# A change to a kernel

A Trainium2 kernel in raw Bass. Each change is traced through the code before it is run; then its result is given, and at the end why.

## The inputs

From the reference program:

~~~python
kernel_name = 'mk_adj_resnorm_d2_adj_r2_5be5c9'
~~~

The reference program's inputs, by name, type and shape:

~~~text
x: float32 [16, 512, 384]
adj: float32 [16, 512, 512]
L0_gnn_Wq: float32 [384, 384]
L0_gnn_bq: float32 [384]
L0_gnn_Wk: float32 [384, 384]
L0_gnn_bk: float32 [384]
L0_gnn_Wv: float32 [384, 384]
L0_gnn_bv: float32 [384]
L0_gnn_beta: float32 []
L1_gnn_W_left: float32 [2, 384, 384]
L1_gnn_W_right: float32 [2, 384, 384]
L1_gnn_W_lin: float32 [2, 384, 384]
L1_gnn_b_lin: float32 [2, 384]
L1_gnn_ln_a: float32 [2, 384]
L1_gnn_ln_b: float32 [2, 384]
~~~

## The kernel

This version passes the check below. Parts that the changes do not touch are left out, as marked.

~~~python
from contextlib import ExitStack
import concourse.bass as bass
from concourse import mybir
from concourse.alu_op_type import AluOpType as ALU
F32 = mybir.dt.float32
F32R = mybir.dt.float32r
ACT = mybir.ActivationFunctionType
NB, N, D, H = 16, 512, 384, 12
HD = D // H
P = 128
NT = N // P
DC = D // P
HG = P // HD
NEG = 9.0e15
BIG = 3.0e38
def wait(eng, sem, value):
    if isinstance(value, int) and value <= 0:
        return
    eng.wait_ge(sem, value)
def settle(eng, i, passed):
    if not isinstance(i, int):
        eng.sem_inc(passed, 1)
class Shared:
    def __init__(self, nc, ctx):
        def sb(name, shape, dt=F32):
            return ctx.enter_context(nc.sbuf_tensor(name, shape, dt))
        def sem(name):
            return ctx.enter_context(nc.semaphore(name))
        self.weights = [sb(f"weights{n}", [P, 2, DC, D], F32R) for n in range(3)]
        self.ident = sb("ident", [P, P])
        self.x_raw = sb("x_raw", [P, NT * D])
        self.y = sb("y", [P, NT, D])
        self.aT0 = sb("aT0", [P, NT, N])
        self.up0 = [sb(f"up0_{t}", [P, N - t * P]) for t in range(NT)]
        self.tri_low = sb("tri_low", [P, P])
        self.tri_up = sb("tri_up", [P, P])
        self.pick_low = sb("pick_low", [P, P], mybir.dt.uint32)
        self.diag_t = sb("diag_t", [P, P])
        with ExitStack() as early:
            def over(name, shape, dt=F32):
                return early.enter_context(nc.sbuf_tensor(name, shape, dt))
            stages = [over(f"w_stage{n}", [P, DC, D]) for n in range(2)]
            over("beside_stages", [P, 2 * DC * (N - D)])
            self.bias0 = over("bias0", [P, NT, N])
            self.q_part = [over(f"q_part{s}", [P, N], F32R) for s in range(2)]
            self.k_part = [over(f"k_part{s}", [P, N], F32R) for s in range(2)]
            self.v0 = over("v_sb0", [P, NT, D])
            self.bias_t = over("bias_t", [P, N])
        self.xs = sb("xs", [P, 2, DC, N], F32R)
        self.m_left = sb("m_left", [P, 2, DC, N], F32R)
        self.m_right = sb("m_right", [P, 2, DC, N], F32R)
# ... lines 52 to 54 left out
        self.p_done, self.p_hi, self.p_lo = sem("p_done"), sem("p_hi"), sem("p_lo")
        self.xin_loaded, self.a_loaded0, self.diag_step = sem("xin_loaded"), sem("a_loaded0"), sem("diag_step")
        self.masks_ready, self.x1_stored = sem("masks_ready"), sem("x1_stored")
def build_diagonal(nc, pool, shared, aT, up, t, done):
    wait(pool, shared.diag_step, done)
    nc.gpsimd.tensor_tensor(shared.diag_t[:, :], aT[:, t, t * P:(t + 1) * P], shared.tri_low[:, :],
                            ALU.mult).then_inc(shared.diag_step, 1)
    nc.gpsimd.tensor_tensor(up[t][:, 0:P], up[t][:, 0:P], shared.tri_up[:, :],
                            ALU.mult).then_inc(shared.diag_step, 1)
    wait(pool, shared.diag_step, done + 2)
    nc.gpsimd.tensor_tensor(up[t][:, 0:P], up[t][:, 0:P], shared.diag_t[:, :],
                            ALU.add).then_inc(shared.diag_step, 1)
def make_identity(nc, pool, ident, sem):
    pool.memset(ident[:, :], 0.0).then_inc(sem, 1)
    pool.wait_ge(sem, 1)
    pool.affine_select(out=ident[:, :], in_=ident[:, :], compare_op=ALU.not_equal, fill=1.0, base=0,
                       pattern=[[-1, P]], channel_multiplier=1).then_inc(sem, 1)
def phase_a(nc, shared, x, xT, adj, Wq, bq, Wk, bk, Wv, bv, beta, first_weights, adjT, x1_dram):
    SLOTS = 6
    SUBS = HG * NT
    TILES = SLOTS * SUBS
    RING = 8
    ITERS = NB // 2
    PASSES = ((0, 0), (0, 1), (1, 0))
    SCALE = -1.0 / float(HD) ** 0.5
    PE_Q, PE_K, PE_O = (3, 4, 6), (7, 8, 10), 10
    PE_V_EVEN, PE_V_ODD = (0, 0, 1), (13, 14, 15)
    ACT_Q, ACT_O, ACT_K, ACT_X = 7, 7, 11, (11, 12, 13)
    DVE_V_EVEN, DVE_INVERT, DVE_Q, DVE_O, DVE_K = 4, 4, 8, 10, 13
    DVE_MOMENTS = (7, 9, 13, 15)
    ACT_WEIGHTS, PE_FEATURES, ACT_FEATURES, DVE_FEATURES = (8, 10, 12), (3, 7, 11), (5, 9, 13), (6, 10, 14)
    with ExitStack() as ctx:
        def sb(name, shape, dt=F32):
            return ctx.enter_context(nc.sbuf_tensor(name, shape, dt))
        def ps(name, shape):
            return ctx.enter_context(nc.psum_tensor(name, shape, F32))
        def sem(name):
            return ctx.enter_context(nc.semaphore(name))
# ... lines 93 to 123 left out
        ps_w = [ps(f"ps_w{r}", [P, N]) for r in range(2)]
# ... lines 125 to 142 left out
        def groups(i, k):
            return i * SLOTS + k
        def graphs(i, k):
            return i * 2 + k // 3
        def tiles(i, k, t):
            return i * TILES + k * SUBS + t
        def before(i, k):
            return (i, k - 1) if k else (i - 1, SLOTS - 1)
        def is_first(i, k):
            return isinstance(i, int) and i == 0 and k == 0
        def has_group(i, k, ahead):
            return not (isinstance(i, int) and i * SLOTS + k + ahead >= NB * 3)
        def has_graph(i, k, ahead):
            return not (isinstance(i, int) and i * 2 + k // 3 + ahead >= NB)
        def in_last(i):
            return isinstance(i, int) and i == ITERS - 1
        def tile_before(i, k, t):
            return (i, k, t - HG) if t >= HG else (*before(i, k), t + SUBS - HG)
        def run(eng, body):
            body(0)
            with eng.Fori(1, ITERS - 1) as i:
                body(i)
            body(ITERS - 1)
        block = ctx.enter_context(nc.Block())
        STACK_DMAS = 3 * HG * 16
        @block.sync
        def _(sp):
            def settle_sp(value):
                settle(sp, value, passed_sp)
            def load_xT(b):
                sp.dma_start(xT_f[:, :, :], xT[b].rearrange("(c p) n -> p c n", p=P)).then_inc(xT_loaded, 16)
            def load_adj(b, u):
                sp.dma_start(bias[u][:, :, :], adj[b].rearrange("(t p) n -> p t n", p=P)).then_inc(adj_loaded[u], 16)
            def load_x(b):
                sp.dma_start(x_nat[:, :, :], x[b].rearrange("(t p) d -> p t d", p=P)).then_inc(xn_loaded, 16)
            def store_x1(b):
                wait(sp, x1_ready, b + 1)
                settle_sp(b + 1)
                sp.dma_start(x1_dram[b].rearrange("(t p) d -> p t d", p=P), y[:, :, :]).then_inc(x1_stored, 16)
# ... lines 182 to 197 left out
            def load_phase_b():
                sp.wait_ge(k_done, NB * 3)
                sp.wait_ge(pv_done, (NB - 1) * 3 * NT)
                for n, src in enumerate(first_weights):
                    sp.dma_start(shared.stages[n], src.rearrange("(c p) o -> p c o", p=P)).then_inc(w_staged[n], 16)
                sp.wait_ge(x_lo, NB * DC)
                sp.wait_ge(x1_stored, (NB - 2) * 16)
                sp.dma_start(shared.x_raw[:, :].rearrange("p (t d) -> p t d", d=D),
                             x1_dram[0].rearrange("(t p) d -> p t d", p=P)).then_inc(shared.xin_loaded, 16)
                sp.dma_start(shared.aT0[:, :, :], adjT[0].rearrange("(t p) n -> p t n", p=P)).then_inc(shared.a_loaded0, 16)
                for t in range(NT):
                    sp.dma_start(shared.up0[t][:, :], adj[0][t * P:(t + 1) * P, t * P:N]).then_inc(shared.a_loaded0, 16)
# ... lines 210 to 247 left out
        def _(pe):
            def project_qk(i, k, ahead, w, out, part):
                c = (k + ahead) % 3
                s, t = PASSES[part]
                for h in range(DC):
                    last = nc.tensor.matmul(out[:, :], w[:, s, h, c * P:(c + 1) * P], xTs[:, t, h, :],
                                            start=(part == 0 and h == 0), stop=(part == 2 and h == DC - 1))
                return last
            def project_v(n, part):
                s, t = PASSES[part]
                for h in range(DC):
                    last = nc.tensor.matmul(ps_w[1 - n % 2][:, 0:D], xTs[:, s, h, n * P:(n + 1) * P],
                                            wv[:, t, h, :], start=(part == 0 and h == 0),
                                            stop=(part == 2 and h == DC - 1))
                if part == 2:
                    last.then_inc(v_done, 1)
            def scores(i, k, t):
                n, j = divmod(t, HG)
                if t == 0:
                    wait(pe, q_stacked, (groups(i, k) + 1) * STACK_DMAS)
                    wait(pe, k_stacked, (groups(i, k) + 1) * STACK_DMAS)
                wait(pe, masked, tiles(i, k, t) - 2)
                nc.tensor.matmul(ps_s[(k * SUBS + t) % 3][:, :], q_stack[k % 3][:, j, n * P:(n + 1) * P],
                                 k_stack[k % 3][:, j, :], start=True, stop=True).then_inc(s_done, 1)
            def transpose_p(i, k, t):
                wait(pe, exp_done, tiles(i, k, t) + 1)
                wait(pe, pt_odd if t % 2 else pt_even, i * (TILES // 2) + k * (SUBS // 2) + t // 2)
                for m in range(NT):
                    last = nc.tensor.transpose(ps_t[t % 2][:, m * P:(m + 1) * P],
                                               sm[:, t % RING, m * P:(m + 1) * P], ident[:, :])
                last.then_inc(t_done, 1)
# ... lines 279 to 292 left out
            def transpose_o(i, k):
                wait(pe, o_out, groups(i, k) + 1)
                for n in range(NT):
                    last = nc.tensor.transpose(ps_w[0][:, n * P:(n + 1) * P], oT[:, n * P:(n + 1) * P],
                                               ident[:, :])
                last.then_inc(ot_done, 1)
# ... lines 299 to 344 left out
            def features(c):
                if c == 0:
                    pe.wait_ge(shared.xin_loaded, 16)
                    pe.wait_ge(k_lo, NB * 3)
                else:
                    pe.wait_ge(shared.p_lo, c)
                for n in range(NT):
                    last = nc.tensor.transpose(ps_w[1][:, n * P:(n + 1) * P],
                                               shared.x_raw[:, n * D + c * P:n * D + (c + 1) * P], ident[:, :])
                last.then_inc(shared.p_done, 1)
            def side(r):
                m, c = divmod(r - DC, DC)
                if c == 0:
                    pe.wait_ge(shared.w_split[m], 4)
                if r == DC + 1:
                    pe.wait_ge(normed, NB * 3)
                pe.wait_ge(shared.p_lo, max(DC, r - 1))
                n_mm = 0
                for s, t in ((0, 0), (1, 0), (0, 1)):
                    for h in range(DC):
                        n_mm += 1
                        last = nc.tensor.matmul(ps_w[r % 2][:, :], shared.weights[m][:, s, h, c * P:(c + 1) * P],
                                                xTs[:, t, h, :], start=(n_mm == 1), stop=(n_mm == 9))
                last.then_inc(shared.p_done, 1)
            def weights_split(done, part):
                pe.wait_ge(done, 2 if part == 2 else 1)
            def first_qk(n):
                for part in range(3):
# ... lines 373 to 387 left out
            for n in range(NT):
                pe.wait_ge((k_lo, q_lo, v_out, v_out)[n], max(1, n - 1))
                for part in range(3):
                    project_v(n, part)
            pe.wait_ge(v_out, 4)
            first_qk(1)
            def body(i):
                for k in range(SLOTS):
                    for t in range(SUBS):
                        scores(i, k, t)
                        if t >= HG or not is_first(i, k):
                            transpose_p(*tile_before(i, k, t))
                        share(i, k, t)
                        if in_last(i) and k == SLOTS - 1 and t in PE_FEATURES:
                            features(PE_FEATURES.index(t))
# ... lines 403 to 413 left out
        def _(act):
            def split_x(b, c):
                if c == 0:
                    wait(act, xT_loaded, b * 16 + 16)
                nc.scalar.copy(xTs[:, 0, c, :], xT_f[:, c, :]).then_inc(x_hi, 1)
            def part_hi(i, k, ahead, src, done, col, part, stacked, out):
                c = (k + ahead) % 3
                n = groups(i, k) + ahead
                wait(act, done, n + 1)
                wait(act, stacked, n * STACK_DMAS)
                nc.scalar.activation(part[0][:, :], src[:, :], ACT.Identity, bias=col[:, c:c + 1]).then_inc(out, 1)
            def exps(i, k, t):
                n, j = divmod(t, HG)
                wait(act, masked, tiles(i, k, t) + 1)
                tile = sm[:, t % RING, :]
                nc.scalar.activation(tile, tile, ACT.Exp, bias=least[:, t % RING:t % RING + 1], scale=-1.0,
                                     accum_out=sums[k % 2][:, n, j:j + 1]).then_inc(exp_done, 1)
            def copy_pT(i, k, t):
                n, j = divmod(t, HG)
                wait(act, t_done, tiles(i, k, t) + 1)
                wait(act, pv_done, groups(i, k) * NT + n - 1)
                nc.scalar.copy(pT[n % 2][:, j, :, :],
                               ps_t[1][:, :].rearrange("p (m q) -> p m q", m=NT)).then_inc(pt_odd, 1)
            def copy_o(i, k):
                wait(act, pv_done, (groups(i, k) + 1) * NT)
                wait(act, ot_done, groups(i, k))
                nc.scalar.copy(oT[:, :], ps_o[:, :]).then_inc(o_out, 1)
            def weights_hi(n, w, stage, scale, done, nth=0):
                wait(act, w_staged[n], 16 + nth * 16)
                nc.scalar.activation(w[:, 0, :, :], stage, ACT.Copy, scale=scale).then_inc(done, 1)
            def features_hi(c):
                act.wait_ge(shared.p_done, c + 1)
                if c == 0:
                    act.wait_ge(wq_split, 4)
                    act.wait_ge(wk_split, 4)
                nc.scalar.copy(xTs[:, 0, c, :], ps_w[1][:, :]).then_inc(shared.p_hi, 1)
            def side_hi(r):
                m, c = divmod(r - DC, DC)
                act.wait_ge(shared.p_done, r + 1)
                nc.scalar.copy((shared.m_left, shared.m_right)[m][:, 0, c, :], ps_w[r % 2][:, :]).then_inc(shared.p_hi, 1)
            for c in range(DC):
                split_x(0, c)
# ... lines 456 to 496 left out
        def _(dve):
            def weights_lo(w, stage, scale, done):
                wait(dve, done, 1)
                nc.vector.scalar_tensor_tensor(w[:, 1, :, :], stage, scale, w[:, 0, :, :].bitcast(F32),
                                               ALU.mult, ALU.subtract).then_inc(done, 1)
            def part_lo(i, k, ahead, src, hi, col, part, stacked, out):
                c = (k + ahead) % 3
                n = groups(i, k) + ahead
                wait(dve, hi, n + 1)
                wait(dve, stacked, n * STACK_DMAS)
                nc.vector.scalar_tensor_tensor(part[1][:, :], src[:, :], col[:, c:c + 1], part[0][:, :].bitcast(F32),
                                               ALU.add, ALU.subtract).then_inc(out, 1)
            def mask(i, k, t):
                wait(dve, s_done, tiles(i, k, t) + 1)
                wait(dve, t_done, tiles(i, k, t) - RING + 1)
                if k % 3 == 0 and t == 0:
                    wait(dve, bias_step, (graphs(i, k) + 1) * 3 * NT)
                settle(dve, i, passed_dve)
                nc.vector.tensor_tensor_reduce(out=sm[:, t % RING, :], in0=ps_s[(k * SUBS + t) % 3][:, :],
                                               in1=bias[k // 3][:, t // HG, :],
                                               scale=1.0, scalar=BIG, op0=ALU.add, op1=ALU.min,
                                               accum_out=least[:, t % RING:t % RING + 1]).then_inc(masked, 1)
            def copy_pT(i, k, t):
                n, j = divmod(t, HG)
                wait(dve, t_done, tiles(i, k, t) + 1)
                wait(dve, pv_done, groups(i, k) * NT + n - 1)
                nc.vector.tensor_copy(pT[n % 2][:, j, :, :],
                                      ps_t[0][:, :].rearrange("p (m q) -> p m q", m=NT)).then_inc(pt_even, 1)
            def invert(i, k):
                wait(dve, exp_done, tiles(i, k, SUBS))
                wait(dve, normed, groups(i, k))
                nc.vector.reciprocal(rinv[:, :, :], sums[k % 2][:, :, :]).then_inc(rinv_done, 1)
            def normalise(i, k):
                g = k % 3
                wait(dve, ot_done, groups(i, k) + 1)
                wait(dve, rinv_done, groups(i, k) + 1)
                if g == 0:
                    wait(dve, y_ready, graphs(i, k))
                nc.vector.tensor_tensor(
                    att[:, :, g * P:(g + 1) * P].rearrange("p n (j d) -> p n j d", j=HG),
                    ps_w[0][:, :].rearrange("p (n j d) -> p n j d", n=NT, j=HG),
                    rinv[:, :, :].unsqueeze(3).to_broadcast([P, NT, HG, HD]), ALU.mult).then_inc(normed, 1)
            def values(b, u, n):
                wait(dve, v_done, b * NT + n + 1)
                nc.vector.tensor_tensor(v_sb[u][:, n, :], ps_w[1 - n % 2][:, 0:D], bv_row[:, :],
                                        ALU.add).then_inc(v_out, 1)
            def moments(b, n):
                if n == 0:
                    wait(dve, y_ready, b + 1)
                nc.vector.bn_stats(stats[:, n, :], y[:, n, :]).then_inc(bn_done, 1)
            def mean_var(b):
                wait(dve, bn_done, (b + 1) * NT)
                settle(dve, b, passed_dve)
                for n in range(NT):
                    last = nc.vector.bn_aggr(mv[:, n, :], stats[:, n, :])
                last.then_inc(mv_done, 1)
            def first_bias(n):
                if n == 0:
                    dve.wait_ge(adj_loaded[0], 16)
                    dve.wait_ge(consts, 3)
                wait(dve, bias_step, 3 * n)
                nc.vector.tensor_scalar(bias_t[:, :], bias[0][:, n, :], 0.0, NEG, ALU.is_le,
                                        ALU.mult).then_inc(bias_step, 1)
                dve.wait_ge(bias_step, 3 * n + 1)
                nc.vector.tensor_scalar(bias[0][:, n, :], bias[0][:, n, :], beta_neg[:, 0:1], None,
                                        ALU.mult).then_inc(bias_step, 1)
                dve.wait_ge(bias_step, 3 * n + 2)
                nc.vector.tensor_tensor(bias[0][:, n, :], bias[0][:, n, :], bias_t[:, :],
                                        ALU.add).then_inc(bias_step, 1)
            def features_lo(c):
                dve.wait_ge(shared.p_hi, c + 1)
                nc.vector.tensor_tensor(xTs[:, 1, c, :], ps_w[1][:, :], xTs[:, 0, c, :].bitcast(F32),
                                        ALU.subtract).then_inc(shared.p_lo, 1)
            def side_lo(r):
                m, c = divmod(r - DC, DC)
                dve.wait_ge(shared.p_hi, r + 1)
                to = (shared.m_left, shared.m_right)[m]
                nc.vector.tensor_tensor(to[:, 1, c, :], ps_w[r % 2][:, :], to[:, 0, c, :].bitcast(F32),
                                        ALU.subtract).then_inc(shared.p_lo, 1)
            def finish_last(step):
                b = NB - 1
                if step == 0:
                    wait(dve, normed, NB * 3)
                    wait(dve, xn_loaded, NB * 16)
                    wait(dve, x1_stored, b * 16)
                    nc.vector.tensor_tensor(y[:, :, :], att[:, :, :], x_nat[:, :, :], ALU.add).then_inc(y_ready, 1)
                    for n in range(NT):
                        moments(b, n)
# ... lines 585 to 648 left out
        def _(pool):
            def build_bias(b, u, pair):
                wait(pool, adj_loaded[u], pair * 16 + 16)
                for n in range(NT):
# ... lines 653 to 662 left out
                    nc.gpsimd.tensor_tensor(bias[u][:, n, :], bias[u][:, n, :], bias_t[:, :],
                                            ALU.add).then_inc(bias_step, 1)
            def residual(b):
                wait(pool, normed, b * 3 + 3)
                wait(pool, xn_loaded, b * 16 + 16)
                wait(pool, x1_stored, b * 16)
                nc.gpsimd.tensor_tensor(y[:, :, :], att[:, :, :], x_nat[:, :, :], ALU.add).then_inc(y_ready, 1)
            def inverse_std(b):
                wait(pool, mv_done, b + 1)
                settle(pool, b, passed_pool)
                nc.gpsimd.tensor_scalar(var_e[:, :], mv[:, :, 1], 1e-5, None, ALU.add).then_inc(var_done, 1)
                wait(pool, var_done, b + 1)
                nc.gpsimd.tensor_tensor(rstd[:, :], var_e[:, :], half_neg[:, :], ALU.pow).then_inc(rstd_done, 1)
            def layernorm(b):
                wait(pool, rstd_done, b + 1)
                settle(pool, b, passed_pool)
                for n in range(NT):
                    last = nc.gpsimd.tensor_scalar(y[:, n, :], y[:, n, :], mv[:, n, 0:1], rstd[:, n:n + 1],
                                                   ALU.subtract, ALU.mult)
                last.then_inc(x1_ready, 1)
            def split_x(b):
                for c in range(DC):
                    wait(pool, x_hi, b * DC + c + 1)
                    nc.gpsimd.tensor_tensor(xTs[:, 1, c, :], xT_f[:, c, :], xTs[:, 0, c, :].bitcast(F32),
                                            ALU.subtract).then_inc(x_lo, 1)
            def weights_lo(n):
                w = shared.weights[n]
                pool.wait_ge(shared.w_split[n], 3)
                nc.gpsimd.tensor_tensor(w[:, 1, :, :], shared.stages[n], w[:, 0, :, :].bitcast(F32),
                                        ALU.subtract).then_inc(shared.w_split[n], 1)
# ... lines 693 to 721 left out
            nc.gpsimd.tensor_scalar(tri_up[:, :], tri_low[:, :], -1.0, 1.0, ALU.mult, ALU.add)
            nc.gpsimd.tensor_copy(shared.pick_low[:, :], tri_low[:, :]).then_inc(masks_ready, 1)
            pool.wait_ge(masks_ready, 3)
            pool.wait_ge(shared.a_loaded0, (NT + 1) * 16)
# ... lines 726 to 728 left out
def phase_b(nc, shared, x1_dram, adj, adjT, WT_left, WT_right, WT_lin, b_lin, ln_a, ln_b, ln_a0, ln_b0, out):
    SLOTS = 4
    ITERS = NB // 2
    OUTS = 3 * DC + NT
    HW = D + 2
    EPS_LN, EPS_SUM = 1e-3, 1e-10
    PASSES = ((0, 0), (0, 1), (1, 0))
    with ExitStack() as ctx:
        def sb(name, shape, dt=F32):
            return ctx.enter_context(nc.sbuf_tensor(name, shape, dt))
        def ps(name, shape):
            return ctx.enter_context(nc.psum_tensor(name, shape, F32))
        def sem(name):
            return ctx.enter_context(nc.semaphore(name))
# ... lines 743 to 746 left out
        a_col, b_col = sb("a_col", [P, DC]), sb("b_col", [P, DC])
        a_row, lb_row = sb("a_row", [P, D]), sb("lb_row", [P, D])
        identb, pick_low = shared.ident, shared.pick_low
        half = sb("half", [P, NT])
        half_negb = sb("half_negb", [P, NT])
        aT = [shared.aT0, sb("aT1", [P, NT, N])]
        up = [shared.up0, [sb(f"up1_{t}", [P, N - t * P]) for t in range(NT)]]
        x_in = shared.x_raw[:, :].rearrange("p (t d) -> p t d", d=D)
        x_res = shared.y
        z = sb("z", [P, NT, D])
        hT = [shared.xs, sb("hT1", [P, 2, DC, N], F32R)]
        h_f = [sb(f"h_f{r}", [P, N]) for r in range(2)]
        m_left, m_right = shared.m_left, shared.m_right
        vals = sb("vals", [P, 2, NT, HW], F32R)
        e_row = [sb(f"e_row{r}", [P, N]) for r in range(3)]
        e_diag = sb("e_diag", [P, P])
        e_part = sb("e_part", [P, 2, NT, N], F32R)
        row_sum = sb("row_sum", [P, NT])
        stats, mv = sb("statsb", [P, NT, 6]), sb("mvb", [P, NT, 2])
        var_c, std, den, dens, fac = (sb("var_c", [P, NT]), sb("std", [P, NT]), sb("den", [P, NT]),
                                      sb("dens", [P, NT]), sb("fac", [P, NT]))
        stats2, mv2, var2, rstd2 = (sb("stats2", [P, NT, 6]), sb("mv2", [P, NT, 2]), sb("var2", [P, NT]),
                                    sb("rstd2", [P, NT]))
        ps_p = [ps(f"ps_p{r}", [P, N]) for r in range(2)]
        ps_u = [ps(f"ps_u{r}", [P, N]) for r in range(4)]
        ps_c = [ps(f"ps_c{r}", [P, N]) for r in range(2)]
        rows_loaded, constb = sem("rows_loaded"), sem("constb")
        w1_staged, w1_split = [sem(f"w1_staged{n}") for n in range(3)], [sem(f"w1_split{n}") for n in range(3)]
        passed_dve, passed_pool, passed_sp = sem("passedb_dve"), sem("passedb_pool"), sem("passedb_sp")
        xin_loaded, xres_loaded, a_loaded = (shared.xin_loaded, sem("xres_loaded"),
                                             [shared.a_loaded0, sem("a_loaded1")])
        diag_step = shared.diag_step
        p_done, p_hi, p_full, p_lo = shared.p_done, shared.p_hi, sem("p_full"), shared.p_lo
        u_done, u_read, u_ready, u_exp = sem("u_done"), sem("u_read"), sem("u_ready"), sem("u_exp")
        e_ready, e_hi, e_lo = sem("e_ready"), sem("e_hi"), sem("e_lo")
        c_done, c_read, c_stats, c_mv = sem("c_done"), sem("c_read"), sem("c_stats"), sem("c_mv")
        f_step, den_ready, f_ready, z_ready = sem("f_step"), sem("den_ready"), sem("f_ready"), sem("z_ready")
        affine_a, affine_done, res_done = sem("affine_a"), sem("affine_done"), sem("res_done")
        r_stats, r_mv, r_var, r_rstd = sem("r_stats"), sem("r_mv"), sem("r_var"), sem("r_rstd")
        out_ready, out_stored = sem("out_ready"), sem("out_stored")
        def slots(i, k):
            return i * SLOTS + k
        def is_first(i, k):
            return isinstance(i, int) and i == 0 and k == 0
        def is_last(i, k):
            return isinstance(i, int) and i == ITERS - 1 and k == SLOTS - 1
        def before(i, k):
            return (i, k - 1) if k else (i - 1, SLOTS - 1)
        def after(i, k):
            return (i, k + 1) if k < SLOTS - 1 else (i + 1, 0)
        def finals(i, k):
            return i * 2 + k - 2
        def bank(k, r):
            return (k * OUTS + r) % 2
        def feature_bank(k, c):
            return ps_p[bank(k, c)] if c < 2 else ps_c[0]
        def run(eng, body):
            body(0)
            with eng.Fori(1, ITERS - 1) as i:
                body(i)
            body(ITERS - 1)
        VAL = 3 * DC
        LAYER1 = ((w_left[1], WT_left[1], z[:, 0:DC, :]), (w_right[1], WT_right[1], x_res[:, 0:DC, :]),
                  (w_lin[1], WT_lin[1], aT[1][:, 0:DC, 0:D]))
        DIAG_STEPS = 3 * NT
        ROW_FEATURES = 1
        block = ctx.enter_context(nc.Block())
        @block.sync
        def _(sp):
            def settle_sp(value):
                settle(sp, value, passed_sp)
            def load_adj(b, u):
                sp.dma_start(aT[u][:, :, :], adjT[b].rearrange("(t p) n -> p t n", p=P)).then_inc(a_loaded[u], 16)
                for t in range(NT):
                    sp.dma_start(up[u][t][:, :], adj[b][t * P:(t + 1) * P, t * P:N]).then_inc(a_loaded[u], 16)
            def load_x(b):
                sp.dma_start(x_in[:, :, :], x1_dram[b].rearrange("(t p) d -> p t d", p=P)).then_inc(xin_loaded, 16)
            def load_res(b):
                sp.dma_start(x_res[:, :, :], x1_dram[b].rearrange("(t p) d -> p t d", p=P)).then_inc(xres_loaded, 16)
            def store_out(b):
                wait(sp, out_ready, b + 1)
                settle_sp(b + 1)
                sp.dma_start(out[b].rearrange("(t p) d -> p t d", p=P), x_res[:, :, :]).then_inc(out_stored, 16)
                wait(sp, out_stored, b * 16 + 16)
                settle_sp(b * 16 + 16)
            sp.wait_ge(shared.x1_stored, NB * 16)
            sp.wait_ge(p_done, DC)
            load_x(1)
            for n, (w, src, stage) in enumerate(LAYER1):
                sp.dma_start(stage, src.rearrange("(c p) o -> p c o", p=P)).then_inc(w1_staged[n], 16)
            for dst, src in ((a_col, ln_a0), (b_col, ln_b0)):
                sp.dma_start(dst[:, :], src).then_inc(rows_loaded, 16)
            for dst, src in ((b_row[0], b_lin[0]), (b_row[1], b_lin[1]), (a_row, ln_a[1]), (lb_row, ln_b[1])):
                sp.dma_start(dst[:, :], src.partition_broadcast(P)).then_inc(rows_loaded, 16)
            sp.wait_ge(w1_split[2], 2)
            load_adj(1, 1)
            sp.wait_ge(w1_split[1], 2)
            load_res(0)
            def body(i):
                for k in range(SLOTS):
                    last_iter = isinstance(i, int) and i == ITERS - 1
                    if k in (0, 3) and not (k == 3 and last_iter) and not is_first(i, k):
                        b = i * 2 + (1 if k == 0 else 2)
                        wait(sp, p_done, slots(i, 0) * OUTS + DC if k == 0 else slots(i, 1) * OUTS + DC)
                        settle_sp(slots(i, 0) * OUTS + DC if k == 0 else slots(i, 1) * OUTS + DC)
                        load_x(b)
                    if k == 3 and not last_iter:
                        wait(sp, e_ready, slots(i, 3) * NT)
                        settle_sp(slots(i, 3) * NT)
                        load_adj(i * 2 + 2, 0)
                    if k == 0 and not (isinstance(i, int) and i == 0):
                        wait(sp, e_ready, slots(i, 0) * NT)
                        settle_sp(slots(i, 0) * NT)
                        load_adj(i * 2 + 1, 1)
                        store_out(i * 2 - 2)
                        load_res(i * 2 - 1)
                    if k == 1 and not (isinstance(i, int) and i == 0):
                        store_out(i * 2 - 1)
                        load_res(i * 2)
            run(sp, body)
            store_out(NB - 2)
            load_res(NB - 1)
            store_out(NB - 1)
        @block.tensor
        def _(pe):
            def features(i, k, c):
# ... lines 873 to 877 left out
                if c < 2:
                    wait(pe, p_lo, slots(i, k) * OUTS + c - 1)
                else:
                    wait(pe, c_read, (slots(i, k) - 2) * NT + 3)
                for n in range(NT):
                    last = nc.tensor.transpose(feature_bank(k, c)[:, n * P:(n + 1) * P],
                                               src[:, n, c * P:(c + 1) * P], identb[:, :])
                last.then_inc(p_done, 1)
            def sides(i, k):
                l = k // 2
                wait(pe, p_hi, slots(i, k) * OUTS + DC)
                for m, w in enumerate((w_left[l], w_right[l])):
                    if isinstance(i, int) and i == 0 and k == 2:
                        pe.wait_ge(w1_split[m], 2)
                    for c in range(DC):
                        r = DC + m * DC + c
                        wait(pe, p_lo, slots(i, k) * OUTS + r - 1)
                        n_mm = 0
                        for s, t in ((0, 0), (1, 0), (0, 1)):
                            if t == 1 and r == DC:
                                wait(pe, p_lo, slots(i, k) * OUTS + DC)
                            for h in range(DC):
                                n_mm += 1
                                last = nc.tensor.matmul(ps_p[bank(k, r)][:, :], w[:, s, h, c * P:(c + 1) * P],
                                                        hT[k % 2][:, t, h, :], start=(n_mm == 1), stop=(n_mm == 9))
                        last.then_inc(p_done, 1)
            def values(i, k):
                l = k // 2
                if isinstance(i, int) and i == 0 and k == 2:
                    pe.wait_ge(w1_split[2], 2)
                for n in range(NT):
                    r = VAL + n
                    wait(pe, p_lo, slots(i, k) * OUTS + r - 1)
                    n_mm = 0
                    for s, t in PASSES:
                        for h in range(DC):
                            n_mm += 1
                            last = nc.tensor.matmul(ps_p[bank(k, r)][:, 0:D], hT[k % 2][:, s, h, n * P:(n + 1) * P],
                                                    w_lin[l][:, t, h, :], start=(n_mm == 1), stop=(n_mm == 9))
                    last.then_inc(p_done, 1)
            def scores(i, k, t):
                wait(pe, u_read, slots(i, k) * NT + t - 1)
                if t == 0:
                    wait(pe, p_lo, slots(i, k) * OUTS + 3 * DC)
                for side, (m, lo, hi) in enumerate(((m_left, 0, max(2, t + 1) * P),
                                                    (m_right, min(t, NT - 2) * P, N))):
                    n_mm = 0
                    for s, q in PASSES:
                        for h in range(DC):
                            n_mm += 1
                            last = nc.tensor.matmul(ps_u[(2 * t + side) % 4][:, lo:hi],
                                                    m[:, s, h, t * P:(t + 1) * P], hT[k % 2][:, q, h, lo:hi],
                                                    start=(n_mm == 1), stop=(n_mm == 9))
                last.then_inc(u_done, 1)
            def context(i, k):
                wait(pe, e_lo, slots(i, k) * NT + NT)
                wait(pe, p_lo, slots(i, k) * OUTS + OUTS)
                for n in range(NT):
                    wait(pe, c_read, slots(i, k) * NT + n - 1)
                    n_mm = 0
                    for t in range(NT):
                        for s, q in PASSES:
                            n_mm += 1
                            last = nc.tensor.matmul(ps_c[n % 2][:, 0:HW], e_part[:, s, t, n * P:(n + 1) * P],
                                                    vals[:, q, t, :], start=(n_mm == 1), stop=(n_mm == 3 * NT))
                    last.then_inc(c_done, 1)
            pe.wait_ge(shared.w_split[2], 4)
            pe.wait_ge(constb, 1)
            def body(i):
                for k in range(SLOTS):
                    if not is_first(i, k):
                        context(*before(i, k))
                    values(i, k)
                    for t in range(NT):
                        scores(i, k, t)
                        if t == ROW_FEATURES and not is_last(i, k):
                            for c in range(DC):
                                features(*after(i, k), c)
                    if not is_last(i, k):
                        sides(*after(i, k))
# ... lines 958 to 960 left out
        def _(act):
            def features_hi(i, k, c):
                wait(act, p_done, slots(i, k) * OUTS + c + 1)
                src = feature_bank(k, c)
                if k < 2:
                    nc.scalar.copy(hT[k % 2][:, 0, c, :], src[:, :]).then_inc(p_hi, 1)
                else:
                    nc.scalar.activation(hT[k % 2][:, 0, c, :], src[:, :], ACT.Relu, bias=b_col[:, c:c + 1],
                                         scale=a_col[:, c:c + 1]).then_inc(p_hi, 1)
                    wait(act, p_lo, slots(i, k) * OUTS + c - 1)
                    nc.scalar.activation(h_f[c % 2][:, :], src[:, :], ACT.Relu, bias=b_col[:, c:c + 1],
                                         scale=a_col[:, c:c + 1]).then_inc(p_full, 1)
            def sides_hi(i, k, r):
                m = m_left if r < 2 * DC else m_right
                wait(act, p_done, slots(i, k) * OUTS + r + 1)
                nc.scalar.copy(m[:, 0, r % DC, :], ps_p[bank(k, r)][:, :]).then_inc(p_hi, 1)
            def values_hi(i, k):
                for n in range(NT):
                    wait(act, p_done, slots(i, k) * OUTS + VAL + n + 1)
                    nc.scalar.copy(vals[:, 0, n, 0:D], ps_p[bank(k, VAL + n)][:, 0:D]).then_inc(p_hi, 1)
            def exp_row(i, k, t):
                wait(act, u_ready, slots(i, k) * NT + t + 1)
                nc.scalar.activation(e_row[t % 3][:, :], e_row[t % 3][:, :], ACT.Exp,
                                     scale=1.0 / float(D) ** 0.5).then_inc(u_exp, 1)
            def row_hi(i, k, t):
                wait(act, e_ready, slots(i, k) * NT + t + 1)
                nc.scalar.copy(e_part[:, 0, t, :], e_row[t % 3][:, :]).then_inc(e_hi, 1)
            def body(i):
                for k in range(SLOTS):
                    values_hi(i, k)
                    if is_first(i, k):
                        for n, (w, src, stage) in enumerate(LAYER1):
                            act.wait_ge(w1_staged[n], 16)
                            nc.scalar.copy(w[:, 0, :, :], stage).then_inc(w1_split[n], 1)
                        act.wait_ge(rows_loaded, 6 * 16)
                    nxt = None if is_last(i, k) else after(i, k)
                    exp_row(i, k, 0)
                    if nxt:
                        features_hi(*nxt, 0)
                    exp_row(i, k, 1)
                    row_hi(i, k, 0)
                    if nxt:
                        features_hi(*nxt, 1)
                        features_hi(*nxt, 2)
                    row_hi(i, k, 1)
                    exp_row(i, k, 2)
                    row_hi(i, k, 2)
                    exp_row(i, k, 3)
                    if nxt:
                        sides_hi(*nxt, DC)
                    row_hi(i, k, 3)
                    if nxt:
                        for r in range(DC + 1, 3 * DC):
                            sides_hi(*nxt, r)
            run(act, body)
        @block.vector
        def _(dve):
            def features_lo(i, k, c):
                wait(dve, p_hi, slots(i, k) * OUTS + c + 1)
                if k < 2:
                    whole = feature_bank(k, c)
                else:
                    wait(dve, p_full, (i * 2 + k - 2) * DC + c + 1)
                    whole = h_f[c % 2]
                nc.vector.tensor_tensor(hT[k % 2][:, 1, c, :], whole[:, :], hT[k % 2][:, 0, c, :].bitcast(F32),
                                        ALU.subtract).then_inc(p_lo, 1)
            def sides_lo(i, k, r):
                m = m_left if r < 2 * DC else m_right
                wait(dve, p_hi, slots(i, k) * OUTS + r + 1)
                nc.vector.tensor_tensor(m[:, 1, r % DC, :], ps_p[bank(k, r)][:, :],
                                        m[:, 0, r % DC, :].bitcast(F32), ALU.subtract).then_inc(p_lo, 1)
            def values_lo(i, k):
                for n in range(NT):
                    wait(dve, p_hi, slots(i, k) * OUTS + VAL + n + 1)
                    nc.vector.tensor_tensor(vals[:, 1, n, 0:D], ps_p[bank(k, VAL + n)][:, 0:D],
                                            vals[:, 0, n, 0:D].bitcast(F32), ALU.subtract).then_inc(p_lo, 1)
            def mask_row(i, k, t):
                u, row, at = k % 2, e_row[t % 3], t * P
                left, right = ps_u[(2 * t) % 4], ps_u[(2 * t + 1) % 4]
                wait(dve, u_done, slots(i, k) * NT + t + 1)
                wait(dve, u_ready, slots(i, k) * NT + t)
                wait(dve, e_lo, slots(i, k) * NT + max(t - 2, 0))
                if t == 0 and k < 2:
                    wait(dve, diag_step, (i * 2 + k + 1) * DIAG_STEPS)
# ... lines 1045 to 1051 left out
            def weigh_row(i, k, t):
                row = e_row[t % 3]
                wait(dve, u_exp, slots(i, k) * NT + t + 1)
                nc.vector.tensor_tensor(row[:, :], row[:, :], aT[k % 2][:, t, :], ALU.mult).then_inc(e_ready, 1)
            def context_out(i, k):
                for n in range(NT):
                    wait(dve, c_done, slots(i, k) * NT + n + 1)
                    nc.vector.tensor_copy(row_sum[:, n:n + 1], ps_c[n % 2][:, D:D + 1])
                    nc.vector.scalar_tensor_tensor(z[:, n, :], b_row[k // 2][:, :], ps_c[n % 2][:, D:D + 1],
                                                   ps_c[n % 2][:, 0:D], ALU.mult, ALU.add).then_inc(c_read, 1)
                    if n:
                        moments(i, k, n - 1)
# ... lines 1064 to 1069 left out
            def moments(i, k, n):
                wait(dve, c_read, slots(i, k) * NT + n + 1)
                nc.vector.bn_stats(stats[:, n, :], z[:, n, :]).then_inc(c_stats, 1)
            def scale_context(i, k):
                wait(dve, den_ready, slots(i, k) + 1)
                nc.vector.reciprocal(fac[:, :], dens[:, :]).then_inc(f_ready, 1)
                wait(dve, f_ready, slots(i, k) + 1)
                for n in range(NT):
                    last = nc.vector.tensor_scalar(z[:, n, :], z[:, n, :], mv[:, n, 0:1], fac[:, n:n + 1],
                                                   ALU.subtract, ALU.mult)
                last.then_inc(z_ready, 1)
            def residual(b, step):
                pair = slice(step % 2 * 2, step % 2 * 2 + 2)
                if step < 2:
                    wait(dve, affine_done, b * 2 + step + 1)
                    wait(dve, xres_loaded, b * 16 + 16)
                    nc.vector.scalar_tensor_tensor(x_res[:, pair, :], z[:, pair, :], 0.0, x_res[:, pair, :],
                                                   ALU.max, ALU.add).then_inc(res_done, 1)
                    return
                wait(dve, res_done, b * 2 + step - 1)
# ... lines 1090 to 1098 left out
            def layernorm(b):
                wait(dve, r_rstd, b + 1)
                for n in range(NT):
                    last = nc.vector.tensor_scalar(x_res[:, n, :], x_res[:, n, :], mv2[:, n, 0:1], rstd2[:, n:n + 1],
                                                   ALU.subtract, ALU.mult)
                last.then_inc(out_ready, 1)
# ... lines 1105 to 1154 left out
            dve.wait_ge(affine_a, 2 * NB - 1)
            nc.vector.tensor_tensor(first_part, first_part, lb_row[:, :].unsqueeze(1).to_broadcast([P, 2, D]),
                                    ALU.add).then_inc(affine_done, 1)
            for step in (0, 2, 1, 3):
                residual(NB - 1, step)
            layernorm(NB - 1)
        @block.gpsimd
        def _(pool):
            def diagonals(b, u, pair):
                wait(pool, a_loaded[u], (pair + 1) * (NT + 1) * 16)
                for t in range(NT):
                    build_diagonal(nc, pool, shared, aT[u], up[u], t, b * DIAG_STEPS + 3 * t)
            def denominators(i, k):
                n = slots(i, k)
                wait(pool, c_mv, n + 1)
                wait(pool, f_ready, n)
                settle(pool, i, passed_pool)
                nc.gpsimd.tensor_scalar(var_c[:, :], mv[:, :, 1], D / (D - 1.0), None, ALU.mult).then_inc(f_step, 1)
                nc.gpsimd.tensor_scalar(den[:, :], row_sum[:, :], EPS_LN, EPS_LN * EPS_SUM, ALU.mult,
                                        ALU.add).then_inc(f_step, 1)
                wait(pool, f_step, n * 3 + 2)
                nc.gpsimd.tensor_tensor(std[:, :], var_c[:, :], half[:, :], ALU.pow).then_inc(f_step, 1)
                wait(pool, f_step, n * 3 + 3)
                nc.gpsimd.tensor_tensor(dens[:, :], std[:, :], den[:, :], ALU.add).then_inc(den_ready, 1)
            def row_lo(i, k, t):
                wait(pool, e_hi, slots(i, k) * NT + t + 1)
                nc.gpsimd.tensor_tensor(e_part[:, 1, t, :], e_row[t % 3][:, :], e_part[:, 0, t, :].bitcast(F32),
                                        ALU.subtract).then_inc(e_lo, 1)
            def affine(i, k, part, step):
                b = finals(i, k)
                rows = z[:, 2 * part:2 * part + 2, :]
                row, done = ((a_row, affine_a), (lb_row, affine_done))[step]
                if step == 0:
                    wait(pool, z_ready, slots(i, k) + 1)
                else:
                    wait(pool, affine_a, b * 2 + part + 1)
                nc.gpsimd.tensor_tensor(rows, rows, row[:, :].unsqueeze(1).to_broadcast([P, 2, D]),
                                        (ALU.mult, ALU.add)[step]).then_inc(done, 1)
            def inverse_std(i, b):
                wait(pool, r_mv, b + 1)
                settle(pool, i, passed_pool)
                nc.gpsimd.tensor_scalar(var2[:, :], mv2[:, :, 1], 1e-5, None, ALU.add).then_inc(r_var, 1)
                wait(pool, r_var, b + 1)
                nc.gpsimd.tensor_tensor(rstd2[:, :], var2[:, :], half_negb[:, :], ALU.pow).then_inc(r_rstd, 1)
            for n, (w, src, stage) in enumerate(LAYER1):
                pool.wait_ge(w1_split[n], 1)
                nc.gpsimd.tensor_tensor(w[:, 1, :, :], stage, w[:, 0, :, :].bitcast(F32),
                                        ALU.subtract).then_inc(w1_split[n], 1)
            pool.wait_ge(constb, 1)
            pool.wait_ge(rows_loaded, 6 * 16)
            def body(i):
                for k in range(SLOTS):
                    bi, bk = before(i, k)
                    final = bk >= 2 and not is_first(i, k)
                    if not is_first(i, k):
                        denominators(bi, bk)
                    if final:
                        affine(bi, bk, 0, 0)
                        affine(bi, bk, 0, 1)
                        affine(bi, bk, 1, 0)
                    row_lo(i, k, 0)
                    if final:
                        affine(bi, bk, 1, 1)
                    for t in range(1, NT):
                        row_lo(i, k, t)
                    if final:
                        inverse_std(i, finals(bi, bk))
# ... lines 1222 to 1232 left out
def gnn_kernel(nc, x, xT, adj, adjT, Wq, bq, Wk, bk, Wv, bv, beta, WT_left, WT_right, WT_lin, b_lin, ln_a, ln_b, ln_a0, ln_b0, out):
    x1_dram = nc.dram_tensor("x1_scratch", [NB, N, D], F32, kind="Internal").ap()
    with ExitStack() as ctx:
        shared = Shared(nc, ctx)
        phase_a(nc, shared, x, xT, adj, Wq, bq, Wk, bk, Wv, bv, beta, (WT_left[0], WT_right[0], WT_lin[0]), adjT,
                x1_dram)
        nc.all_engine_barrier()
        phase_b(nc, shared, x1_dram, adj, adjT, WT_left, WT_right, WT_lin, b_lin, ln_a, ln_b, ln_a0, ln_b0, out)
def kernel(x, adj, L0_gnn_Wq, L0_gnn_bq, L0_gnn_Wk, L0_gnn_bk, L0_gnn_Wv, L0_gnn_bv, L0_gnn_beta,
# ... lines 1242 to 1245 left out
    def by_chunk(v):
        return np.transpose(np.reshape(v, (DC, P)))
# ... lines 1248 to 1258 left out
    for name, a in ins.items():
        a = np.ascontiguousarray(a)
        arrays[f"in_{name}"] = a
        aps.append(nc.dram_tensor(f"in_{name}", a.shape, mybir.dt.from_np(a.dtype), kind="ExternalInput").ap())
    out = nc.dram_tensor("out_0", (NB, N, D), F32, kind="ExternalOutput").ap()
# ... lines 1264 to 1266 left out
~~~

## The check

Each version is built for the chip and then run in the instruction-level simulator with its race detector on. The run must end, and the outputs must be finite and agree with the reference within bounds. A version can fail by a data race, a semaphore race, a deadlock, NaN or inf, wrong values, a read of memory that it has not written, or a refusal by the build. The simulator fills memory that was never written with NaN and refuses most reads of bytes that still belong to an earlier tile.

## Change 1, to the kernel above

~~~diff
--- before.py
+++ after.py
@@ -756,6 +756,8 @@
         z = sb("z", [P, NT, D])
         hT = [shared.xs, sb("hT1", [P, 2, DC, N], F32R)]
         h_f = [sb(f"h_f{r}", [P, N]) for r in range(2)]
+        h_ends = [sb(f"h_ends{e}", [P, DC, P]) for e in range(2)]
+        m_ends = [sb(f"m_ends{e}", [P, DC, P]) for e in range(2)]
         m_left, m_right = shared.m_left, shared.m_right
         vals = sb("vals", [P, 2, NT, HW], F32R)
         e_row = [sb(f"e_row{r}", [P, N]) for r in range(3)]
@@ -778,6 +780,7 @@
         diag_step = shared.diag_step
         p_done, p_hi, p_full, p_lo = shared.p_done, shared.p_hi, sem("p_full"), shared.p_lo
         u_done, u_read, u_ready, u_exp = sem("u_done"), sem("u_read"), sem("u_ready"), sem("u_exp")
+        corners_ready = sem("corners_ready")
         e_ready, e_hi, e_lo = sem("e_ready"), sem("e_hi"), sem("e_lo")
         c_done, c_read, c_stats, c_mv = sem("c_done"), sem("c_read"), sem("c_stats"), sem("c_mv")
         f_step, den_ready, f_ready, z_ready = sem("f_step"), sem("den_ready"), sem("f_ready"), sem("z_ready")
@@ -919,8 +922,13 @@
                 wait(pe, u_read, slots(i, k) * NT + t - 1)
                 if t == 0:
                     wait(pe, p_lo, slots(i, k) * OUTS + 3 * DC)
-                for side, (m, lo, hi) in enumerate(((m_left, 0, max(2, t + 1) * P),
-                                                    (m_right, min(t, NT - 2) * P, N))):
+                    wait(pe, corners_ready, slots(i, k) + 1)
+                for side, (m, lo, hi) in enumerate(((m_left, 0, (t + 1) * P), (m_right, t * P, N))):
+                    if hi - lo == P:
+                        for h in range(DC):
+                            last = nc.tensor.matmul(ps_u[(2 * t + side) % 4][:, lo:hi], m_ends[side][:, h, :],
+                                                    h_ends[side][:, h, :], start=(h == 0), stop=(h == DC - 1))
+                        continue
                     n_mm = 0
                     for s, q in PASSES:
                         for h in range(DC):
@@ -1164,6 +1172,13 @@
                 wait(pool, a_loaded[u], (pair + 1) * (NT + 1) * 16)
                 for t in range(NT):
                     build_diagonal(nc, pool, shared, aT[u], up[u], t, b * DIAG_STEPS + 3 * t)
+            def corners(i, k):
+                wait(pool, p_lo, slots(i, k) * OUTS + 3 * DC)
+                for e, (m, nodes) in enumerate(((m_left, slice(0, P)), (m_right, slice(N - P, N)))):
+                    for to, parts in ((m_ends[e], m), (h_ends[e], hT[k % 2])):
+                        last = nc.gpsimd.tensor_tensor(to[:, :, :], parts[:, 0, :, nodes].bitcast(F32),
+                                                       parts[:, 1, :, nodes].bitcast(F32), ALU.add)
+                last.then_inc(corners_ready, 1)
             def denominators(i, k):
                 n = slots(i, k)
                 wait(pool, c_mv, n + 1)
@@ -1206,6 +1221,7 @@
                 for k in range(SLOTS):
                     bi, bk = before(i, k)
                     final = bk >= 2 and not is_first(i, k)
+                    corners(i, k)
                     if not is_first(i, k):
                         denominators(bi, bk)
                     if final:
~~~

### Trace

1. The diff, hunk by hunk.
 - Phase B allocations: `h_ends` and `m_ends`, two SBUF tensors each, `[P, DC, P]` F32.
 - Semaphores: new `corners_ready`.
 - PE `scores`: at `t == 0` a new wait on `corners_ready`; column ranges become `(0, (t+1)*P)` and `(t*P, N)`; a range of width P uses three plain F32 matmuls from `m_ends`/`h_ends` into `ps_u[(2*t+side)%4]`.
 - GpSimd: new `corners(i, k)`, which waits on `p_lo`, reads `m_left`, `m_right` and `hT[k % 2]`, and writes the four new tensors.
 - GpSimd `body`: `corners(i, k)` comes first in each slot, ahead of `denominators(bi, bk)`.

2. Space. Each new tensor takes 3*128*4 = 1536 bytes per partition, so growth is 6144.
 - Shared: weights 27648, ident 512, x_raw 6144, y 6144, aT0 8192, up0 5120, four 512-byte tensors 2048, and xs/m_left/m_right 36864. The sum is 92672. The early stack also totals 36864, so it adds nothing beyond the tensors that reuse it.
 - Phase B: a second-layer weight set of 27648 and `b_row` 3072 (their allocation lines are left out; sizes inferred from use), `a_row`/`lb_row` 3072, aT1 8192, up1 5120, z 6144, hT1 12288, h_f 4096, vals 12352, e_row 6144, e_diag 512, e_part 16384, and about 440 of small tensors. That is about 105464.
 - The total before the change is about 198136, and after it about 204280. The Trainium skill's SBUF page gives about 208 KiB usable, or 212992. Roughly 8.7 KB remains.

3. Ranges by hand.
 - t=0: left 0:128 (width P, end path, side 0); right 0:512.
 - t=1: left 0:256; right 128:512.
 - t=2: left 0:384; right 256:512.
 - t=3: left 0:512; right 384:512 (width P, end path, side 1).
 The end path therefore runs only for (t=0, side 0) and (t=3, side 1). `m_ends[0]`/`h_ends[0]` hold nodes 0:128, matching `m_left` columns `t*P` at t=0. `m_ends[1]`/`h_ends[1]` hold `N-P:N` = 384:512, matching t=3. The indices agree.

4. Does the reader touch columns no longer written? Lost are t=0 left 128:256 and t=3 right 256:384. Part of `mask_row` (1045 to 1051) is left out. Its printed names `at = t * P`, `left`, `right` and the mask name `pick_low` fit left of the diagonal, right of it, and a picked diagonal block. The remaining ranges still cover 0:(t+1)*P of left and t*P:N of right, which is all a lower/upper split needs. Nothing printed reads the lost columns; this stays a residual risk.

5. Operand legality. The PE operands are both F32, lhsT `[P, 128]` and rhs `[P, 128]`, with F32 output of 128 columns in one PSUM bank. `start=(h == 0)`, `stop=(h == DC - 1)` makes one group. Sides 0 and 1 of one t use different banks (0/1 or 2/3), so no other open group shares the bank. On GpSimd all operands are SBUF, and `parts[:, 0, :, nodes].bitcast(F32)` is 4 bytes to 4 bytes, shape `[P, 3, 128]` like the output. `last` is assigned in the `continue` branch too, so at t=3 `last.then_inc(u_done, 1)` attaches to the third end matmul, the final one. `u_done` rises by one per t as before.

6. Values. The parts are hi (F32R) and lo = whole - hi, so hi + lo in fp32 restores the whole to close to fp32 accuracy. The old three-pass product dropped lo*lo; a plain F32 product from the sums is at least comparable. No numeric trouble appears.

7. Are the inputs of `corners` complete? It waits for `p_lo` at `slots*13 + 9`. Only DVE increments `p_lo`: three features, six sides, then four values per slot. Slot 0 needs 9, supplied in phase A by `features_lo` (3) and `side_lo` (6), followed by the all-engine barrier. Slot 1 needs 22, slot 63 needs 828. Each lo instruction waits on the `p_hi` of its own piece before reading hi, so ACT's writes are covered as well. For k >= 2, `features_hi` writes hi with the first activation, which carries that `p_hi`. All bytes read are therefore written, and ordered transitively.

8. Is one increment on the last of four GpSimd instructions enough? The earlier three carry none. The Trainium skill's GPSIMD page says an instruction completes when all eight cores are done, and the tensor engine page calls each Q7 strict FIFO. Each core works its own 16 partitions in order, so completion of the fourth on every core implies the first three. No instruction among the four reads another's output, so the cross-core stale-read hazard does not arise.

9. Can `corners(n+1)` overwrite `m_ends`/`h_ends` while PE still reads slot n? `corners(n+1)` needs `p_lo` >= (n+1)*13+9, which needs `p_done` of r=8 for slot n+1, incremented by `sides(*after(i, k))`. PE runs that after all four `scores(i, k, t)`, and matmuls complete in program order. Thus every read of slot n is finished.

10. Can the sources be overwritten during `corners(n)`? `m_left` is rewritten by `sides_hi` of n+1, which waits on `p_done` from PE sides issued after `scores(n, 0)`, which waited `corners_ready` n+1. `hT[n % 2]` is rewritten by `features_hi` of n+2, whose transposes come at t=1 of slot n+1, later still. Both DVE lo writes follow the matching ACT writes. Ordered.

11. Deadlock at the start. GpSimd first does the LAYER1 lo parts, waiting on `w1_split[n]` from ACT after `values_hi(0, 0)`. PE issues `values` before `scores(0, 0, 0)`, so ACT gets its `p_done`; DMA staging needs only `x1_stored` and `p_done` 3. `corners(0, 0)` then finds `p_lo` >= 9 and releases PE.

12. Steady state. `corners(n)` now precedes `denominators(n-1)`. It needs sides of n, hence scores of n-1, hence `u_read` from DVE; any `row_lo(n-1, ·)` needed on the way is earlier on GpSimd. Could a DVE `sides_lo` for n sit behind `scale_context(n-1)`, which waits `den_ready`? On PE, `sides(n)` precedes `context(n-1)`, and r=8 waits `p_lo` through r=7, so at least those five precede `context_out(n-1)` on DVE; the placement of the sixth is in the left-out DVE body.

13. A second cycle to test: `inverse_std` stands in GpSimd slot n-1, ahead of `corners(n)`, and waits `r_mv`. If DVE issued that `r_mv` only after `mask_row(n, 0)`, then `scores(n, 0)` would wait on `corners(n)` behind it. The DVE order is left out; the printed lines show `residual` fed by affine work done at the start of that GpSimd slot, and show no such cycle.

14. Semaphore race: `corners_ready` has one incrementing engine and a monotone target `slots+1`; `p_lo` has DVE alone. GpSimd's register-valued wait followed by `tensor_tensor` has the form used in `row_lo`.

15. Weighing. No fault is established. The riskiest new access is the GpSimd rewrite of `m_ends`/`h_ends` against PE reads of the previous slot, closed by `wait(pool, p_lo, slots(i, k) * OUTS + 3 * DC)` together with `sides` following `scores` on PE. The remaining risks are the unseen DVE order (a hang) and the unseen columns of `mask_row`. The forecast is a pass.

Verdict before the run: it passes the check (chance of passing: 80 in 100).

### Result

The version passed the check.

## Why change 1 passed

A near version failed with a data race:

~~~text
PsumBankConflict: PSUM bank conflict (core 0): DVE READ(ps_w1) and the earlier Activation READ(ps_w1) both use PSUM bank 7, partitions 0-31, and nothing orders them: the earlier instruction is Activation instruction #1331 and engine DVE is only synchronized with Activation instructions through #1327.
Prior Instruction I-7142 : ACT TensorCopy wait:S[w_split1]>=4 out=[dt.float32r@xs_set:[[3072, 128], [1, 512]]] in=[dt.float32@ps_w1_set:[[512, 128], [1, 512]]]  update:S[p_hi]++1
Current Instruction I-9245 : DVE TensorCopy wait:S[p_done]>=1 out=[dt.float32@h_ends0_set:[[768, 128], [1, 256]]] in=[dt.float32@ps_w1_set:[[512, 128], [384, 2], [1, 128]]] 
~~~

From that version to this one (the hunks that bear on the fault; 6 others are left out):

~~~diff
--- before.py
+++ after.py
@@ -569,6 +565,4 @@
                                         ALU.add).then_inc(bias_step, 1)
             def features_lo(c):
-                dve.wait_ge(shared.p_done, c + 1)
-                nc.vector.tensor_copy(shared.h_ends0[:, c, :, :], ends_of(ps_w[1]))
                 dve.wait_ge(shared.p_hi, c + 1)
                 nc.vector.tensor_tensor(xTs[:, 1, c, :], ps_w[1][:, :], xTs[:, 0, c, :].bitcast(F32),
@@ -576,7 +570,4 @@
             def side_lo(r):
                 m, c = divmod(r - DC, DC)
-                dve.wait_ge(shared.p_done, r + 1)
-                corner = (slice(0, P), slice(N - P, N))[m]
-                nc.vector.tensor_copy((shared.m_left0, shared.m_right3)[m][:, c, :], ps_w[r % 2][:, corner])
                 dve.wait_ge(shared.p_hi, r + 1)
                 to = (shared.m_left, shared.m_right)[m]
@@ -1032,21 +1025,14 @@
         def _(dve):
             def features_lo(i, k, c):
+                wait(dve, p_hi, slots(i, k) * OUTS + c + 1)
                 if k < 2:
-                    wait(dve, p_done, slots(i, k) * OUTS + c + 1)
                     whole = feature_bank(k, c)
                 else:
                     wait(dve, p_full, (i * 2 + k - 2) * DC + c + 1)
                     whole = h_f[c % 2]
-                nc.vector.tensor_copy(h_ends[k % 2][:, c, :, :], ends_of(whole))
-                wait(dve, p_hi, slots(i, k) * OUTS + c + 1)
                 nc.vector.tensor_tensor(hT[k % 2][:, 1, c, :], whole[:, :], hT[k % 2][:, 0, c, :].bitcast(F32),
                                         ALU.subtract).then_inc(p_lo, 1)
             def sides_lo(i, k, r):
                 m = m_left if r < 2 * DC else m_right
-                wait(dve, p_done, slots(i, k) * OUTS + r + 1)
-                if r < 2 * DC:
-                    nc.vector.tensor_copy(m_left0[:, r % DC, :], ps_p[bank(k, r)][:, 0:P])
-                else:
-                    nc.vector.tensor_copy(m_right3[:, r % DC, :], ps_p[bank(k, r)][:, N - P:N])
                 wait(dve, p_hi, slots(i, k) * OUTS + r + 1)
                 nc.vector.tensor_tensor(m[:, 1, r % DC, :], ps_p[bank(k, r)][:, :],
@@ -1187,4 +1173,11 @@
                 for t in range(NT):
                     build_diagonal(nc, pool, shared, aT[u], up[u], t, b * DIAG_STEPS + 3 * t)
+            def corners(i, k):
+                wait(pool, p_lo, slots(i, k) * OUTS + 3 * DC)
+                for e, (m, nodes) in enumerate(((m_left, slice(0, P)), (m_right, slice(N - P, N)))):
+                    for to, parts in ((m_ends[e], m), (h_ends[e], hT[k % 2])):
+                        last = nc.gpsimd.tensor_tensor(to[:, :, :], parts[:, 0, :, nodes].bitcast(F32),
+                                                       parts[:, 1, :, nodes].bitcast(F32), ALU.add)
+                last.then_inc(corners_ready, 1)
             def denominators(i, k):
                 n = slots(i, k)
~~~

The riskiest point is the source of the full-precision corner operands. This version builds them on GpSimd from SBUF: `corners` waits with `wait(pool, p_lo, slots(i, k) * OUTS + 3 * DC)`, so both parts of every feature and side of that slot exist, and it never touches PSUM. DVE's read of a feature or a side in a PSUM bank stays behind `p_hi`, which ACT's read of the same bank increments, so the two readers take turns.

In phase A, the near version's `features_lo` copied the corners straight from PSUM on DVE, after `dve.wait_ge(shared.p_done, c + 1)` only. `p_done` comes from PE and also releases ACT's `features_hi`. Its message names the pair: ACT I-7142 reading `ps_w1` and updating `p_hi`, and DVE I-9245 reading `ps_w1` into `h_ends0` with `wait:S[p_done]>=1`, both in bank 7, partitions 0-31. The rule, from the message and the PSUM page alike, is that two engines may not access one bank and quadrant together, reads included. In this version `features_lo` reads that bank once per chunk, after its wait on `p_hi`.

Reuse of `m_ends` and `h_ends` is closed by the same wait: slot n+1's count needs `sides`, which PE issues after slot n's `scores`.

On a chip. No chip run of this version is shown, and a pass in the simulator leaves that open.

The trace in hindsight. The forecast was right. Steps 7 and 9 decided it: `p_lo` 13n+9 covers every source byte and also protects the rewrite. Step 12's reason is false for "at least those five precede `context_out(n-1)`": r=8 waits for `p_lo` 13n+7, which is three features and four sides, r=3 to r=6; the fifth, r=7, is not forced by that wait. The 13n+9 recounts, but step 7's slot 63 does not exist: eight iterations of four slots end at slot 31, which needs 412. Step 2's total is partly inferred from left-out allocations; step 4 guesses at `mask_row`; steps 12 and 13 leave the DVE order open. The pass settles the space and, in the simulator, the columns read and the feared hang. No step compared DVE's and ACT's reads of one PSUM bank, the near version's fault; `corners` reads SBUF only.

To carry over. When an added copy reads a PSUM bank that another engine also reads, check that a semaphore orders the two readers, not only each of them behind the matmul. A copy rebuilt from SBUF parts needs instead a wait that covers both parts and the earlier readers of its destination.
